# A change to a kernel

A Trainium2 kernel in raw Bass. Each change is traced through the code before it is run; then its result is given, and at the end why.

## The inputs

From the reference program:

~~~python
kernel_name = 'mk_gnn_resnorm_d2_gnn_r32_d3fb3a'
~~~

The reference program's inputs, by name, type and shape:

~~~text
x: float32 [3125, 128]
src: int32 [103125]
dst: int32 [103125]
edge_attr_64: float32 [103125, 64]
edge_weight: float32 [103125]
L1_gnn_W_node: float32 [128, 128]
L1_gnn_W_edge: float32 [128, 64]
L1_gnn_a: float32 [4, 96]
~~~

## The kernel

This version passes the check below. Parts that the changes do not touch are left out, as marked.

~~~python
from contextlib import ExitStack
import numpy as np
import concourse.bass as bass
from concourse import mybir
F32, BF16, I32 = mybir.dt.float32, mybir.dt.bfloat16, mybir.dt.int32
ALU, ACT = mybir.AluOpType, mybir.ActivationFunctionType
AX = mybir.AxisListType
P = 128
N, D, E, DE = 3125, 128, 103125, 64
H, HD = 4, 32
NB = -(-N // P)
NL = N - (NB - 1) * P
NP = NB * P
NT = -(-E // P)
EL = E - (NT - 1) * P
TR = 7
RW = TR * P
RF, RL = divmod(E, RW)
RR = RF + 1
TP = RR * TR
BT = 2 * NB + 1
BTP = BT + 1
HT = BTP // 2
SLOTS = P * NB * BT
REC = 8
SG = 62
SH = SG // 2
NG = NT // SG
assert NG * SG == NT and RR <= P and BT == 51 and HT == 26
LAYERS = 3
EPS = 1e-5
BANK = 512
BPB = BANK // P
RING = 5
assert NB % RING == 0
def banks_of(n):
    return [list(range(s, min(s + BPB, n))) for s in range(0, n, BPB)]
def build(nc, x, src, dst, edge_attr, edge_weight, w_node, w_edge, att, out):
    ctx = ExitStack()
    slots = nc.dram_tensor("slots", (SLOTS + P, REC), F32, kind="Internal").ap()
    adj = nc.dram_tensor("adj", (NB, P, NP), F32, kind="Internal").ap()
    with ctx:
        def sb(name, shape, dt, c=ctx):
            return c.enter_context(nc.sbuf_tensor(name, shape, dt))
        def sem(name):
            return ctx.enter_context(nc.semaphore(name))
        ident = sb("ident", [P, P], F32)
        identb = sb("identb", [P, P], BF16)
        ones = sb("ones", [P, P], F32)
# ... lines 50 to 54 left out
        acc = sb("acc", [P, NB, D], F32)
        rec = sb("rec", [P, TP, REC], F32)
        slot_i = sb("slot_i", [P, TP], I32)
        st_rec = sb("st_rec", [P, 2, SH, REC], F32)
        st_slot = sb("st_slot", [P, 2, SH], I32)
        acat = sb("acat", [P, 3, H], F32)
        wn = sb("wn", [P, D], F32)
        we2 = sb("we2", [P, 2, DE], F32)
        wext = sb("wext", [P, D + 2 * H], F32)
        wedge = sb("wedge", [P, 2 * H], F32)
        with ExitStack() as c:
            src_i, dst_i, w_r = sb("src_i", [P, RW], I32, c), sb("dst_i", [P, RW], I32, c), sb("w_r", [P, RW], F32, c)
            ti = sb("ti", [P, 2, RW], I32, c)
            srcb, dstb = sb("srcb", [P, RW], F32, c), sb("dstb", [P, RW], F32, c)
            src1, dst1 = sb("src1", [P, RW], F32, c), sb("dst1", [P, RW], F32, c)
            same = sb("same", [P, RW], F32, c)
            tmp = sb("tmp", [P, 4, RW], F32, c)
            rank = sb("rank", [P, RW], F32, c)
            lasts = sb("lasts", [P, NB], F32, c)
# ... lines 74 to 94 left out
        with ExitStack() as c:
# ... lines 96 to 109 left out
            msp = sb("msp", [P, 3, H], BF16, c)
            emn = sb("emn", [P, H], F32, c)
            me = sb("me", [P, BTP, H], F32, c)
            ex = sb("ex", [P, BTP, H + 1], F32, c)
            msg = sb("msg", [P, 2, BPB, D], F32, c)
            hsp = sb("hsp", [P, NB, 3, D + 2 * H], BF16, c)
        st = sb("st", [P, 4, NB], F32)
        hx = ablk[:, 0:2, :].rearrange("p r n -> p (r n)")[:, 0:NB * (D + 2 * H)].rearrange("p (b n) -> p b n", b=NB)
        bank = [ctx.enter_context(nc.psum_tensor(f"bank{i}", [P, BANK], F32)) for i in range(8)]
        names = """consts clears ld_idx ld_w ld_x zeroed ea0 ea1 first_ready base_ready ahead_bc
            ahead_ready base_ps wt_ps wt_sb eaT_ps eaT_sb se_ps se_free rec_se place_ready place_ps place_sb
            place_free rec_ready staged armed half0 half1 landed need_ready edge_done
            r3a r3b r3_free0 r3_free1 oh_ready oh_used0 row_ps row_free row_sb diag_ps row_add adj_out
            a0 a1 a2 a3 a4 a_used0 a_used1 a_used2 a_used3 a_used4 stage_sb stage_free lay_ps lay_sb lay_T cur_sb
            x1_ready x1T_ps x1T_sb h_ps h_sb h_split
            r6_in r6_free s6_ready tr_ps tr_sb at_ps at_sb atT_ps z_sb zT_ps zs_sb v_ps m_sb emn_sb mg_ps arg_sb ex_sb
            hg_ps msg_sb msg_used num_free y_sb outs rs_var rs_std""".split()
        s = {n: sem(n) for n in names}
        e_rows = lambda t: t[0:RF * RW].rearrange("(r w) -> r w", w=RW)
# ... lines 129 to 131 left out
        def _(sp):
# ... lines 133 to 136 left out
            for h in range(H):
                sp.dma_start(acat[h * HD:(h + 1) * HD, :, h], att[h, :].rearrange("(k d) -> d k", k=3),
                             allow_slow_non_contiguous=True).then_inc(s["ld_w"], 16)
            sp.dma_start(wn[:, :], w_node).then_inc(s["ld_w"], 16)
            for k in range(2):
                sp.dma_start(we2[:, k, :], w_edge).then_inc(s["ld_w"], 16)
            def load_attr(g, buf, tiles=SH, last=0):
                view = edge_attr[bass.ds(g * (SG * P), SG * P), :] if not last else None
                if view is not None:
                    view = view.rearrange("(k u p) d -> k p u d", k=2, p=P)
                    for k in range(2):
                        sp.dma_start(ea[:, buf, :, k, :], view[k]).then_inc(s[f"ea{buf}"], 16)
                else:
                    e0 = g * SG * P
                    sp.dma_start(ea[:, buf, :, 0, :], edge_attr[e0:e0 + SH * P, :].rearrange("(u p) d -> p u d", p=P))\
                        .then_inc(s[f"ea{buf}"], 16)
                    e0 += SH * P
                    sp.dma_start(ea[:, buf, 0:SH - 1, 1, :],
                                 edge_attr[e0:e0 + (SH - 1) * P, :].rearrange("(u p) d -> p u d", p=P))\
                        .then_inc(s[f"ea{buf}"], 16)
                    e0 += (SH - 1) * P
                    sp.dma_start(ea[0:EL, buf, SH - 1, 1, :], edge_attr[e0:E, :]).then_inc(s[f"ea{buf}"], 16)
            load_attr(0, 0)
            load_attr(1, 1)
# ... lines 161 to 165 left out
            sp.dma_start(xs[0:NL, NB - 1, :], x[(NB - 1) * P:N, :]).then_inc(s["ld_x"], 16)
            sp.dma_start(slots[0:SLOTS, :].rearrange("(p j t) f -> p j (t f)", p=P, j=NB),
                         zrec[:, :].rearrange("p (o n) -> p o n", o=1).broadcast_to([P, NB, BT * REC]))\
                .then_inc(s["zeroed"], 16)
            sp.dma_start(slots[SLOTS:SLOTS + P, :], zrec[:, 0:REC]).then_inc(s["zeroed"], 16)
            with sp.Fori(1, NG // 2) as g2:
                for buf in range(2):
                    sp.wait_ge(s["eaT_ps"], (g2 * 2 + (buf - 1)) * -(-SH // BPB))
                    load_attr(g2 * 2 + buf, buf)
            sp.wait_ge(s["eaT_ps"], (NG - 2) * -(-SH // BPB))
            load_attr(NG - 1, 0, last=1)
            sp.wait_ge(s["landed"], 2 * NG + 2)
            sp.wait_ge(s["edge_done"], 2)
            all_slots = slots[0:SLOTS, :].rearrange("(p t) f -> p (t f)", p=P)
            with sp.Fori(0, NB) as j:
                for c in range(2):
                    sp.wait_ge(s[f"r3_free{c}"], j)
                    n = HT if c == 0 else HT - 1
                    sp.dma_start(r3[:, c, 0:n, :].rearrange("p t f -> p (t f)"),
                                 all_slots[:, bass.ds(j * (BT * REC) + c * HT * REC, n * REC)])\
                        .then_inc(s["r3a" if c == 0 else "r3b"], 16)
            sp.wait_ge(s["adj_out"], 16 * NB)
            with sp.Fori(0, LAYERS * NB // RING) as r:
                for u in range(RING):
                    sp.wait_ge(s[f"a_used{u}"], r)
                    sp.dma_start(ablk[:, u, :], adj[bass.ds((r % (NB // RING)) * RING + u, 1), :, :]
                                 .rearrange("o p n -> (o p) n")).then_inc(s[f"a{u}"], 16)
            sp.wait_ge(s["h_split"], 1)
            with sp.Fori(0, NB) as j:
                sp.wait_ge(s["r6_free"], j)
                sp.dma_start(r6[:, 0:BT, :].rearrange("p t f -> p (t f)"),
                             all_slots[:, bass.ds(j * (BT * REC), BT * REC)]).then_inc(s["r6_in"], 16)
            sp.wait_ge(s["y_sb"], 1)
            sp.dma_start(out[0:(NB - 1) * P, :].rearrange("(b p) d -> p b d", p=P), cur[:, 0:NB - 1, :])\
                .then_inc(s["outs"], 16)
            sp.dma_start(out[(NB - 1) * P:N, :], cur[0:NL, NB - 1, :]).then_inc(s["outs"], 16)
            sp.wait_ge(s["outs"], 32)
        @block.gpsimd
        def _(pool):
            pool.memset(src_i[:, :], -1).then_inc(s["clears"], 1)
            pool.memset(dst_i[:, :], NP - 1).then_inc(s["clears"], 1)
            pool.memset(acat[:, :, :], 0.0).then_inc(s["clears"], 1)
            pool.memset(zrec[:, :], 0.0).then_inc(s["clears"], 1)
            c = s["consts"]
            pool.memset(w_r[:, :], 0.0).then_inc(c, 1)
            pool.memset(ident[:, :], 0.0).then_inc(c, 1)
            pool.memset(identb[:, :], 0.0).then_inc(c, 1)
            pool.memset(ones[:, :], 1.0).then_inc(c, 1)
            pool.memset(upper[:, :], 1.0).then_inc(c, 1)
            pool.memset(xs[:, NB - 1, :], 0.0).then_inc(c, 1)
            pool.memset(trash[:, 1:2], 1.0).then_inc(c, 1)
            pool.memset(zerob[:, :], 0.0).then_inc(c, 1)
            pool.memset(rec[:, :, 3:4], 0.0).then_inc(c, 1)
            pool.wait_ge(c, 9)
            pool.affine_select(out=ident[:, :], in_=ident[:, :], compare_op=ALU.not_equal, fill=1.0, base=0,
                               pattern=[[-1, P]], channel_multiplier=1).then_inc(c, 1)
            pool.affine_select(out=identb[:, :], in_=identb[:, :], compare_op=ALU.not_equal, fill=1.0, base=0,
                               pattern=[[-1, P]], channel_multiplier=1).then_inc(c, 1)
            pool.affine_select(out=upper[:, :], in_=upper[:, :], compare_op=ALU.is_ge, fill=0.0, base=-1,
                               pattern=[[1, P]], channel_multiplier=-1).then_inc(c, 1)
            pool.affine_select(out=trash[:, 1:2], in_=trash[:, 1:2], compare_op=ALU.is_ge, fill=0.0, base=EL - 1,
                               pattern=[[0, 1]], channel_multiplier=-1).then_inc(c, 1)
            pool.iota(trash[:, 0:1], pattern=[[0, 1]], base=SLOTS, channel_multiplier=1,
                      allow_small_or_imprecise_dtypes=True).then_inc(c, 1)
            pool.iota(iota_n[:, :], pattern=[[1, P]], base=1, channel_multiplier=0,
                      allow_small_or_imprecise_dtypes=True).then_inc(c, 1)
            pool.iota(iota_nt[:, :, :], pattern=[[1, P], [0, BTP]], base=1, channel_multiplier=0,
                      allow_small_or_imprecise_dtypes=True).then_inc(c, 1)
            pool.wait_ge(s["zeroed"], 32)
            pool.wait_ge(s["rec_ready"], 1)
            pool.wait_ge(s["rec_se"], NG)
            with pool.Fori(0, NG) as g:
                for k in range(2):
                    half = s[f"half{k}"]
                    pool.wait_ge(half, g * (16 * SH))
                    pool.sem_inc(s["landed"], 1)
                    pool.tensor_copy(st_rec[:, k, :, :], rec[:, bass.ds(g * SG + k * SH, SH), :]).then_inc(s["staged"], 1)
                    pool.tensor_copy(st_slot[:, k, :], slot_i[:, bass.ds(g * SG + k * SH, SH)]).then_inc(s["staged"], 1)
                    pool.wait_ge(s["staged"], g * 4 + (2 * k + 2))
                    pool.sem_inc(s["armed"], 1)
                    for u in range(SH):
                        pool.indirect_dma_start(
                            out=slots, out_offset=bass.IndirectOffsetOnAxis(ap=st_slot[:, k, u:u + 1], axis=0),
                            in_=st_rec[:, k, u, :], in_offset=None).then_inc(half, 16)
            for k in range(2):
                pool.wait_ge(s[f"half{k}"], NG * 16 * SH)
                pool.sem_inc(s["landed"], 1)
        @block.tensor
        def _(pe):
            pe.wait_ge(s["consts"], 16)
            pe.wait_ge(s["ld_w"], 16 * (H + 3))
            pe.transpose(bank[0][:, 0:D], wn[:, :], ident[:, :])
            pe.matmul(bank[1][:, 0:2 * H], wn[:, :], acat[:, 0:2, :].rearrange("p k h -> p (k h)"),
                      start=True, stop=True)
            pe.matmul(bank[2][:, 0:H], we2[:, :, :].rearrange("p k d -> p (k d)"), acat[:, 2, :],
                      start=True, stop=True).then_inc(s["wt_ps"], 1)
            pe.wait_ge(s["first_ready"], 1)
            pe.matmul(bank[3][:, 0:P], ones[:, :], diag[:, :], start=True, stop=True).then_inc(s["ahead_bc"], 1)
            pe.wait_ge(s["ahead_ready"], 1)
            pe.matmul(bank[4][:, 0:NB], ahead[:, :], lasts[:, :], start=True, stop=True).then_inc(s["base_ps"], 1)
            pe.wait_ge(s["wt_sb"], 1)
            chunks = [list(range(u, min(u + BPB, SH))) for u in range(0, SH, BPB)]
            NC = len(chunks)
            def group(g, buf, load_count):
                pe.wait_ge(s[f"ea{buf}"], load_count)
                for ci in range(NC + 1):
                    if ci < NC:
                        r = ci % 2
                        pe.wait_ge(s["eaT_sb"], g * NC + (ci - 1) if ci else g * NC - 0)
                        for k, u in enumerate(chunks[ci]):
                            m = pe.transpose(bank[5 + r][:, k * P:(k + 1) * P],
                                             ea[:, buf, u, :, :].rearrange("p k d -> p (k d)"), ident[:, :])
                        m.then_inc(s["eaT_ps"], 1)
                    if ci >= 1:
                        if ci == 1:
                            pe.wait_ge(s["rec_se"], g)
                        pe.wait_ge(s["eaT_sb"], g * NC + ci)
                        for k, u in enumerate(chunks[ci - 1]):
                            m = pe.matmul(bank[7][:, u * 2 * H:(u + 1) * 2 * H],
                                          eaT[:, (ci - 1) % 2, k * P:(k + 1) * P], wedge[:, :], start=True, stop=True)
                m.then_inc(s["se_ps"], 1)
            with pe.Fori(0, NG // 2) as g2:
                for buf in range(2):
                    group(g2 * 2 + buf, buf, (g2 + 1) * 32)
            group(NG - 1, 0, NG // 2 * 32 + 48)
            pe.wait_ge(s["place_ready"], 1)
            for n in range(4 * TR):
                f, b = n // TR, n % TR
                if n >= 2:
                    pe.wait_ge(s["place_sb"], n - 1)
                a = (rank, w_r, src1, dst1)[f]
                pe.transpose(bank[n % 2][:, 0:P], a[:, b * P:(b + 1) * P], ident[:, :]).then_inc(s["place_ps"], 1)
            groups = banks_of(NB)
            with pe.Fori(0, NB) as j:
                for i in range(NB):
                    if i % BPB == 0:
                        pe.wait_ge(s["row_free"], j * len(groups) + i // BPB)
                    n = 0
                    for t in (2 * i, 2 * i + 1):
                        c, u = divmod(t, HT)
                        if u == 0:
                            pe.wait_ge(s["oh_ready"], j * 2 + (c + 1))
                        for k in range(3):
                            m = pe.matmul(bank[i // BPB][:, i % BPB * P:(i % BPB + 1) * P], oh_d[:, c, :, u],
                                          oh_w[:, c, k, :, u], start=(n == 0), stop=(n == 5))
                            n += 1
                    if i == groups[i // BPB][-1]:
                        m.then_inc(s["row_ps"], 1)
                    elif 2 * i + 1 == HT - 1:
                        m.then_inc(s["oh_used0"], 1)
                pe.wait_ge(s["row_add"], j)
                for k in range(3):
                    m = pe.matmul(bank[7][:, 0:P], oh_d[:, 1, :, BT - 1 - HT], oh_w[:, 1, k, :, BT - 1 - HT],
                                  start=(k == 0), stop=(k == 2))
                m.then_inc(s["diag_ps"], 1)
            with pe.Fori(0, LAYERS) as l:
                pe.wait_ge(s["row_sb"], NB * len(groups))
                pe.wait_ge(s["cur_sb"], l * len(groups) + 1)
                for g, bs in enumerate(groups):
                    pe.matmul(bank[g][:, 0:len(bs) * P], zerob[:, 0:P], zerob[:, 0:len(bs) * P], start=True, stop=False)
                with pe.Fori(0, NB // RING) as r:
                    for u in range(RING):
                        pe.wait_ge(s[f"a{u}"], (l * (NB // RING) + r + 1) * 16)
                        pe.wait_ge(s["stage_sb"], l * NB + r * RING + (u + 1))
                        for g, bs in enumerate(groups):
                            w = len(bs) * P
                            m = pe.matmul(bank[g][:, 0:w], stage[:, u, :], ablk[:, u, g * BANK:g * BANK + w],
                                          start=False, stop=False)
                        m.then_inc(s[f"a_used{u}"], 1)
                for g, bs in enumerate(groups):
                    m = pe.matmul(bank[g][:, 0:len(bs) * P], zerob[:, 0:P], zerob[:, 0:len(bs) * P], start=False, stop=True)
                    m.then_inc(s["lay_ps"], 1)
                for g, bs in enumerate(groups):
                    pe.wait_ge(s["lay_sb"], l * len(groups) + (g + 1))
                    for k, b in enumerate(bs):
                        m = pe.transpose(bank[g][:, k * P:(k + 1) * P], curT[:, b * P:(b + 1) * P], ident[:, :])
# ... lines 342 to 347 left out
            W = D + 2 * H
            for b in range(NB):
                g, k = divmod(b, 3)
                if k == 0:
                    pe.wait_ge(s["x1T_sb"], len(groups))
                    if g >= 8:
                        pe.wait_ge(s["h_sb"], g - 7)
                m = pe.matmul(bank[g % 8][:, k * W:(k + 1) * W], curT[:, b * P:(b + 1) * P], wext[:, :],
                              start=True, stop=True)
                if k == 2 or b == NB - 1:
                    m.then_inc(s["h_ps"], 1)
            pe.wait_ge(s["h_split"], 1)
            NQ = BTP // BPB
            with pe.Fori(0, NB) as j:
                pe.wait_ge(s["num_free"], j)
                pe.wait_ge(s["s6_ready"], j + 1)
                for n in range(2 * NQ):
                    q, k = divmod(n, 2)
                    if n >= 4:
                        pe.wait_ge(s["tr_sb"], j * (2 * NQ) + (n - 3))
                    for v in range(BPB):
                        t = BPB * q + v
                        if k == 0:
                            m = pe.transpose(bank[n % 4][:, v * P:(v + 1) * P], d6[:, t, :], ident[:, :])
                        else:
                            m = pe.transpose(bank[n % 4][:, 0:BANK // 2].bitcast(BF16)[:, v * P:(v + 1) * P],
                                             s6[:, :, t], identb[:, :])
                    m.then_inc(s["tr_ps"], 1)
                for t in range(BT):
                    if t % BPB == 0:
                        pe.wait_ge(s["tr_sb"], j * (2 * NQ) + (2 * (t // BPB) + 2))
                    o = bank[4 + t // 40][:, t % 40 * 3 * H:(t % 40 + 1) * 3 * H]
                    hs = hsp[:, t // 2, :, :] if t < BT - 1 else hsp[:, bass.ds(j, 1), :, :].rearrange("p o k n -> p (o k) n")
# ... lines 381 to 404 left out
                for q in range(NQ + 1):
# ... lines 406 to 416 left out
                    if q >= 1:
                        pe.wait_ge(s["msg_sb"], j * NQ + q)
                        for v in range(BPB):
                            t = BPB * (q - 1) + v
                            if t < BT:
                                pe.matmul(bank[5][:, 0:D], d6[:, t, :], msg[:, (q - 1) % 2, v, :],
                                          start=(t == 0), stop=(t == BT - 1))
                                m = pe.matmul(bank[6][:, 0:H + 1], d6[:, t, :], ex[:, t, :],
                                              start=(t == 0), stop=(t == BT - 1))
                        m.then_inc(s["msg_used"], 1)
        @block.scalar
        def _(act):
            act.wait_ge(s["wt_ps"], 1)
            act.copy(wext[:, 0:D], bank[0][:, 0:D])
            act.copy(wext[:, D:D + 2 * H], bank[1][:, 0:2 * H])
            act.mul(wedge[:, :], ones[:, 0:2 * H], 0.0)
            act.drain()
            act.copy(wedge[0:DE, 0:H], bank[2][0:DE, 0:H])
            act.copy(wedge[DE:2 * DE, H:2 * H], bank[2][DE:2 * DE, 0:H])
            act.drain()
            act.nop().then_inc(s["wt_sb"], 1)
            NC = -(-SH // BPB)
            def group(g):
                for ci in range(NC):
                    act.wait_ge(s["eaT_ps"], g * NC + (ci + 1))
                    w = (min(SH, BPB * (ci + 1)) - BPB * ci) * P
                    act.copy(eaT[:, ci % 2, 0:w], bank[5 + ci % 2][:, 0:w]).then_inc(s["eaT_sb"], 1)
                act.wait_ge(s["se_ps"], g + 1)
                act.copy(rec[:, bass.ds(g * SG, SG), H:2 * H].rearrange("p (k u) f -> p u k f", k=2),
                         bank[7][:, 0:SH * 2 * H].rearrange("p (u k f) -> p u k f", k=2, f=H)).then_inc(s["rec_se"], 1)
            with act.Fori(0, NG // 2) as g2:
                for b in range(2):
                    group(g2 * 2 + b)
            group(NG - 1)
            act.nop().then_inc(s["edge_done"], 1)
            groups = banks_of(NB)
            with act.Fori(0, NB) as j:
                act.wait_ge(s["adj_out"], j * 16)
                for g, bs in enumerate(groups):
                    act.wait_ge(s["row_ps"], j * len(groups) + (g + 1))
                    act.copy(arow[:, g * BANK:g * BANK + len(bs) * P], bank[g][:, 0:len(bs) * P])
                    act.drain()
                    act.nop().then_inc(s["row_free"], 1)
                    act.nop().then_inc(s["row_sb"], 1)
                act.wait_ge(s["row_add"], j + 1)
                act.dma_start(adj[bass.ds(j, 1), :, :].rearrange("o p n -> (o p) n"), arow[:, :])\
                    .then_inc(s["adj_out"], 16)
            with act.Fori(0, LAYERS) as l:
                act.wait_ge(s["cur_sb"], l * len(groups) + 1)
                with act.Fori(0, NB // RING) as r:
                    for u in range(RING):
                        act.wait_ge(s[f"a_used{u}"], l * (NB // RING) + r)
                        act.copy(stage[:, u, :], cur[:, bass.ds(r * RING + u, 1), :].rearrange("p o n -> p (o n)"))\
                            .then_inc(s["stage_sb"], 1)
                for g, bs in enumerate(groups):
                    act.wait_ge(s["lay_ps"], l * len(groups) + (g + 1))
                    act.copy(curT[:, g * BANK:g * BANK + len(bs) * P], bank[g][:, 0:len(bs) * P]).then_inc(s["lay_sb"], 1)
            act.wait_ge(s["rs_var"], 1)
            act.activation(st[:, 2, :], st[:, 1, :], ACT.Sqrt).then_inc(s["rs_std"], 1)
            for g, bs in enumerate(groups):
                act.wait_ge(s["x1T_ps"], g + 1)
                act.copy(curT[:, g * BANK:g * BANK + len(bs) * P], bank[g][:, 0:len(bs) * P]).then_inc(s["x1T_sb"], 1)
            W = D + 2 * H
            for g in range(-(-NB // 3)):
                n = min(NB, 3 * g + 3) - 3 * g
                act.wait_ge(s["h_ps"], g + 1)
                act.copy(hx[:, 3 * g:3 * g + n, :].rearrange("p b n -> p (b n)"), bank[g % 8][:, 0:n * W]).then_inc(s["h_sb"], 1)
            act.wait_ge(s["h_split"], 1)
            NQ = BTP // BPB
            with act.Fori(0, NB) as j:
                act.wait_ge(s["num_free"], j)
                for n in range(2 * NQ):
                    q, k = divmod(n, 2)
                    act.wait_ge(s["tr_ps"], j * (2 * NQ) + (n + 1))
                    if k == 0:
                        act.copy(dT[:, BPB * q:BPB * (q + 1), :].rearrange("p t n -> p (t n)"), bank[n % 4][:, :])\
                            .then_inc(s["tr_sb"], 1)
                    else:
                        act.copy(sT[:, BPB * q:BPB * (q + 1), :].rearrange("p t n -> p (t n)"),
                                 bank[n % 4][:, 0:BANK // 2].bitcast(BF16)).then_inc(s["tr_sb"], 1)
                act.wait_ge(s["m_sb"], j + 1)
# ... lines 498 to 500 left out
            act.wait_ge(s["rs_var"], 2)
            act.activation(st[:, 2, :], st[:, 1, :], ACT.Sqrt).then_inc(s["rs_std"], 1)
        @block.vector
        def _(dve):
            def norm(dest, a, part):
                mean, var, std = st[:, 0, :], st[:, 1, :], st[:, 2, :]
                wide = lambda v: v.rearrange("p (b o) -> p b o", o=1).broadcast_to([P, NB, D])
# ... lines 508 to 516 left out
                dve.drain()
                dve.tensor_scalar(var, var, 1.0 / D, EPS, ALU.mult, ALU.add)
                dve.drain()
                dve.nop().then_inc(s["rs_var"], 1)
                dve.wait_ge(s["rs_std"], part)
                dve.reciprocal(st[:, 3, :], std)
                dve.drain()
                dve.tensor_tensor(dest, a, wide(st[:, 3, :]), ALU.mult)
                dve.drain()
            dve.wait_ge(s["ld_idx"], 64)
            dve.wait_ge(s["consts"], 16)
            dve.tensor_single_scalar(ti[:, 0, :], dst_i[:, :], 7, op=ALU.arith_shift_right)
            dve.tensor_single_scalar(ti[:, 1, :], src_i[:, :], 7, op=ALU.arith_shift_right)
            dve.drain()
            dve.tensor_copy(dstb[:, :], ti[:, 0, :])
            dve.tensor_copy(srcb[:, :], ti[:, 1, :])
            dve.drain()
            dve.tensor_scalar(diag[:, :], ident[:, :], dstb[:, 0:1], None, ALU.mult)
            dve.drain()
            dve.nop().then_inc(s["first_ready"], 1)
            dve.tensor_single_scalar(ti[:, 0, :], dst_i[:, :], P - 1, op=ALU.bitwise_and)
            dve.tensor_single_scalar(ti[:, 1, :], src_i[:, :], P - 1, op=ALU.bitwise_and)
# ... lines 539 to 554 left out
            dve.drain()
            dve.nop().then_inc(s["ahead_ready"], 1)
            dve.wait_ge(s["base_ps"], 1)
            dve.tensor_copy(base[:, :], bank[4][:, 0:NB])
# ... lines 559 to 592 left out
            dve.drain()
            dve.nop().then_inc(s["place_ready"], 1)
            for n in range(4 * TR):
                f, b = n // TR, n % TR
# ... lines 597 to 599 left out
            dve.drain()
            dve.tensor_copy(fix[:, 0:1], slot_i[:, NT - 1:NT])
            dve.drain()
            dve.tensor_tensor(fix[:, 1:2], fix[:, 0:1], trash[:, 0:1], ALU.subtract)
            dve.drain()
            dve.tensor_tensor(fix[:, 0:1], fix[:, 1:2], trash[:, 1:2], ALU.mult)
            dve.drain()
            dve.tensor_tensor(slot_i[:, NT - 1:NT], fix[:, 0:1], trash[:, 0:1], ALU.add)
            dve.drain()
            dve.nop().then_inc(s["rec_ready"], 1)
            dve.nop().then_inc(s["edge_done"], 1)
            dve.wait_ge(s["edge_done"], 2)
            dve.memset(r3[:, 1, HT - 1:HT, :], 0.0)
            iota_h = iota_nt[:, :, 0:HT]
            tall = lambda a: a.rearrange("p (o t) -> p o t", o=1).broadcast_to([P, P, HT])
            def one_hots(j, c):
                dve.wait_ge(s["r3a" if c == 0 else "r3b"], j * 16 + 16)
                r = r3[:, c, :, :]
                dve.tensor_copy(loc[:, c, 0, :], r[:, :, 1])
# ... lines 619 to 622 left out
                dve.drain()
                dve.nop().then_inc(s[f"r3_free{c}"], 1)
                dve.tensor_copy(wsp[:, c, 1, :], wres[:, c, 0, :])
                dve.drain()
                dve.tensor_tensor(wres[:, c, 1, :], wres[:, c, 0, :], wsp[:, c, 1, :], ALU.subtract)
                dve.drain()
                dve.tensor_copy(wsp[:, c, 2, :], wres[:, c, 1, :])
                dve.wait_ge(s["oh_used0" if c == 0 else "diag_ps"], j)
                dve.tensor_tensor(oh_s[:, c, :, :], iota_h, tall(loc[:, c, 0, :]), ALU.is_equal)
                dve.tensor_tensor(oh_d[:, c, :, :], iota_h, tall(loc[:, c, 1, :]), ALU.is_equal)
# ... lines 633 to 635 left out
                dve.drain()
                dve.nop().then_inc(s["oh_ready"], 1)
            def add_diagonal(j):
                dve.wait_ge(s["row_sb"], (j + 1) * len(banks_of(NB)))
                dve.wait_ge(s["diag_ps"], j + 1)
                a = arow[:, bass.ds(j * P, P)]
                dve.tensor_tensor(a, a, bank[7][:, 0:P], ALU.add)
                dve.drain()
                dve.nop().then_inc(s["row_add"], 1)
            one_hots(0, 0)
            one_hots(0, 1)
# ... lines 647 to 652 left out
            NGR = len(groups)
            dve.tensor_copy(cur[:, :, :], xs[:, :, :])
            dve.tensor_scalar(acc[:, :, :], xs[:, :, :], 2.0, None, ALU.mult)
            dve.drain()
            dve.nop().then_inc(s["cur_sb"], 1)
            for l in range(LAYERS):
                for g, bs in enumerate(groups):
# ... lines 660 to 664 left out
                    dve.drain()
                    dve.nop().then_inc(s["cur_sb"], 1)
            norm(cur[:, :, :], acc[:, :, :], 1)
            dve.nop().then_inc(s["x1_ready"], 1)
            dve.wait_ge(s["h_sb"], -(-NB // 3))
            for k in range(3):
# ... lines 671 to 680 left out
            dve.drain()
            dve.nop().then_inc(s["h_split"], 1)
            NQ = BTP // BPB
            RH = HT * H
            with dve.Fori(0, NB) as j:
# ... lines 686 to 693 left out
                dve.drain()
                dve.nop().then_inc(s["s6_ready"], 1)
                dve.wait_ge(s["at_ps"], j + 1)
                for lo, hi, b in ((0, 40, 4), (40, BT, 5)):
# ... lines 698 to 701 left out
                dve.drain()
                dve.nop().then_inc(s["r6_free"], 1)
                dve.scalar_tensor_tensor(out=sc[:, 0:BT, :], in0=sc2[:, 0:BT, :], scalar=0.2, in1=sc2[:, 0:BT, :],
                                         op0=ALU.mult, op1=ALU.max)
                dve.drain()
                dve.nop().then_inc(s["at_sb"], 1)
                dve.wait_ge(s["atT_ps"], j + 1)
                dve.tensor_copy(dlT[0:RH, :, :].rearrange("p k n -> p (k n)"), bank[6][0:RH, 2 * P:4 * P])
# ... lines 710 to 718 left out
                dve.drain()
                dve.nop().then_inc(s["z_sb"], 1)
                dve.wait_ge(s["zT_ps"], j + 1)
                dve.tensor_copy(zs[:, :, :].rearrange("p t h -> p (t h)"), bank[7][:, 0:BTP * H])
                dve.drain()
                dve.nop().then_inc(s["zs_sb"], 1)
                dve.wait_ge(s["v_ps"], j + 1)
                dve.tensor_reduce(mm[:, 0, :], bank[0][:, 0:BT * H].rearrange("p (t h) -> p h t", h=H), AX.X, ALU.max)
# ... lines 727 to 736 left out
                dve.drain()
                dve.nop().then_inc(s["m_sb"], 1)
                dve.wait_ge(s["mg_ps"], j + 1)
                for lo, hi, b in ((0, 40, 1), (40, BT, 2)):
# ... lines 741 to 744 left out
                dve.drain()
                dve.nop().then_inc(s["arg_sb"], 1)
                dve.wait_ge(s["ex_sb"], j + 1)
                for q in range(NQ):
# ... lines 749 to 752 left out
                    dve.tensor_tensor(
                        msg[:, q % 2, 0:n, :].rearrange("p t (h d) -> p t h d", h=H),
                        bank[3 + q % 2][:, 0:n * P].rearrange("p (t h d) -> p t h d", h=H, d=HD),
                        ex[:, BPB * q:BPB * q + n, 0:H].rearrange("p t (h o) -> p t h o", o=1).broadcast_to([P, n, H, HD]),
                        ALU.mult).then_inc(s["msg_sb"], 1)
                dve.wait_ge(s["msg_used"], (j + 1) * NQ)
                dve.wait_ge(s["emn_sb"], j + 1)
# ... lines 760 to 770 left out
                dve.drain()
                dve.nop().then_inc(s["num_free"], 1)
            dve.tensor_tensor(acc[:, :, :], acc[:, :, :], cur[:, :, :], ALU.add)
            dve.drain()
            norm(cur[:, :, :], acc[:, :, :], 2)
            dve.nop().then_inc(s["y_sb"], 1)
INPUTS = ["x", "src", "dst", "edge_attr_64", "edge_weight", "L1_gnn_W_node", "L1_gnn_W_edge", "L1_gnn_a"]
def kernel(**inputs):
# ... lines 779 to 782 left out
    for name in INPUTS:
        a = np.ascontiguousarray(inputs[name])
        arrays[f"in_{name}"] = a
        args.append(nc.dram_tensor(f"in_{name}", a.shape, mybir.dt.from_np(a.dtype), kind="ExternalInput").ap())
    out = nc.dram_tensor("out", (N, D), F32, kind="ExternalOutput").ap()
# ... lines 788 to 791 left out
~~~

## The check

Each version is built for the chip and then run in the instruction-level simulator with its race detector on. The run must end, and the outputs must be finite and agree with the reference within bounds. A version can fail by a data race, a semaphore race, a deadlock, NaN or inf, wrong values, a read of memory that it has not written, or a refusal by the build. The simulator fills memory that was never written with NaN and refuses most reads of bytes that still belong to an earlier tile.

## Change 1, to the kernel above

~~~diff
--- before.py
+++ after.py
@@ -114,11 +114,14 @@
             msg = sb("msg", [P, 2, BPB, D], F32, c)
             hsp = sb("hsp", [P, NB, 3, D + 2 * H], BF16, c)
         st = sb("st", [P, 4, NB], F32)
+        upto = sb("upto", [P, NB], F32)
+        need_f = sb("need_f", [P, NB], F32)
+        need = sb("need", [P, NB], I32)
         hx = ablk[:, 0:2, :].rearrange("p r n -> p (r n)")[:, 0:NB * (D + 2 * H)].rearrange("p (b n) -> p b n", b=NB)
         bank = [ctx.enter_context(nc.psum_tensor(f"bank{i}", [P, BANK], F32)) for i in range(8)]
         names = """consts clears ld_idx ld_w ld_x zeroed ea0 ea1 first_ready base_ready ahead_bc
             ahead_ready base_ps wt_ps wt_sb eaT_ps eaT_sb se_ps se_free rec_se place_ready place_ps place_sb
-            place_free rec_ready staged armed half0 half1 landed need_ready edge_done
+            place_free rec_ready staged armed half0 half1 landed need_ready upto_sb upto_ps edge_done
             r3a r3b r3_free0 r3_free1 oh_ready oh_used0 row_ps row_free row_sb diag_ps row_add adj_out
             a0 a1 a2 a3 a4 a_used0 a_used1 a_used2 a_used3 a_used4 stage_sb stage_free lay_ps lay_sb lay_T cur_sb
             x1_ready x1T_ps x1T_sb h_ps h_sb h_split
@@ -174,12 +177,13 @@
                     load_attr(g2 * 2 + buf, buf)
             sp.wait_ge(s["eaT_ps"], (NG - 2) * -(-SH // BPB))
             load_attr(NG - 1, 0, last=1)
-            sp.wait_ge(s["landed"], 2 * NG + 2)
+            sp.wait_ge(s["need_ready"], 1)
             sp.wait_ge(s["edge_done"], 2)
             all_slots = slots[0:SLOTS, :].rearrange("(p t) f -> p (t f)", p=P)
             with sp.Fori(0, NB) as j:
+                sp.wait_ge(s["landed"], sp.value_load(need[0:1, bass.ds(j, 1)], min_val=1, max_val=2 * NG))
                 for c in range(2):
-                    sp.wait_ge(s[f"r3_free{c}"], j)
+                    sp.wait_ge(s[f"r3_free{c}"], j + 1)
                     n = HT if c == 0 else HT - 1
                     sp.dma_start(r3[:, c, 0:n, :].rearrange("p t f -> p (t f)"),
                                  all_slots[:, bass.ds(j * (BT * REC) + c * HT * REC, n * REC)])\
@@ -187,12 +191,12 @@
             sp.wait_ge(s["adj_out"], 16 * NB)
             with sp.Fori(0, LAYERS * NB // RING) as r:
                 for u in range(RING):
-                    sp.wait_ge(s[f"a_used{u}"], r)
+                    sp.wait_ge(s[f"a_used{u}"], r + 1)
                     sp.dma_start(ablk[:, u, :], adj[bass.ds((r % (NB // RING)) * RING + u, 1), :, :]
                                  .rearrange("o p n -> (o p) n")).then_inc(s[f"a{u}"], 16)
             sp.wait_ge(s["h_split"], 1)
             with sp.Fori(0, NB) as j:
-                sp.wait_ge(s["r6_free"], j)
+                sp.wait_ge(s["r6_free"], j + 1)
                 sp.dma_start(r6[:, 0:BT, :].rearrange("p t f -> p (t f)"),
                              all_slots[:, bass.ds(j * (BT * REC), BT * REC)]).then_inc(s["r6_in"], 16)
             sp.wait_ge(s["y_sb"], 1)
@@ -233,25 +237,31 @@
                       allow_small_or_imprecise_dtypes=True).then_inc(c, 1)
             pool.wait_ge(s["zeroed"], 32)
             pool.wait_ge(s["rec_ready"], 1)
-            pool.wait_ge(s["rec_se"], NG)
-            with pool.Fori(0, NG) as g:
+            def scatter(g, k):
+                pool.tensor_copy(st_rec[:, k, :, :], rec[:, bass.ds(g * SG + k * SH, SH), :]).then_inc(s["staged"], 1)
+                pool.tensor_copy(st_slot[:, k, :], slot_i[:, bass.ds(g * SG + k * SH, SH)]).then_inc(s["staged"], 1)
+                pool.wait_ge(s["staged"], g * 4 + (2 * k + 2))
+                pool.sem_inc(s["armed"], 1)
+                for u in range(SH):
+                    pool.indirect_dma_start(
+                        out=slots, out_offset=bass.IndirectOffsetOnAxis(ap=st_slot[:, k, u:u + 1], axis=0),
+                        in_=st_rec[:, k, u, :], in_offset=None).then_inc(s[f"half{k}"], 16)
+            pool.wait_ge(s["rec_se"], 2)
+            for k in range(2):
+                scatter(0, k)
+            with pool.Fori(1, NG) as g:
+                pool.wait_ge(s["rec_se"], g + 2)
                 for k in range(2):
-                    half = s[f"half{k}"]
-                    pool.wait_ge(half, g * (16 * SH))
+                    pool.wait_ge(s[f"half{k}"], g * (16 * SH))
                     pool.sem_inc(s["landed"], 1)
-                    pool.tensor_copy(st_rec[:, k, :, :], rec[:, bass.ds(g * SG + k * SH, SH), :]).then_inc(s["staged"], 1)
-                    pool.tensor_copy(st_slot[:, k, :], slot_i[:, bass.ds(g * SG + k * SH, SH)]).then_inc(s["staged"], 1)
-                    pool.wait_ge(s["staged"], g * 4 + (2 * k + 2))
-                    pool.sem_inc(s["armed"], 1)
-                    for u in range(SH):
-                        pool.indirect_dma_start(
-                            out=slots, out_offset=bass.IndirectOffsetOnAxis(ap=st_slot[:, k, u:u + 1], axis=0),
-                            in_=st_rec[:, k, u, :], in_offset=None).then_inc(half, 16)
+                    scatter(g, k)
             for k in range(2):
                 pool.wait_ge(s[f"half{k}"], NG * 16 * SH)
                 pool.sem_inc(s["landed"], 1)
         @block.tensor
         def _(pe):
+            for u in range(RING):
+                pe.sem_inc(s[f"a_used{u}"], 1)
             pe.wait_ge(s["consts"], 16)
             pe.wait_ge(s["ld_w"], 16 * (H + 3))
             pe.transpose(bank[0][:, 0:D], wn[:, :], ident[:, :])
@@ -271,23 +281,22 @@
                 for ci in range(NC + 1):
                     if ci < NC:
                         r = ci % 2
-                        pe.wait_ge(s["eaT_sb"], g * NC + (ci - 1) if ci else g * NC - 0)
+                        if ci:
+                            pe.wait_ge(s["eaT_sb"], g * NC + (ci - 1))
                         for k, u in enumerate(chunks[ci]):
                             m = pe.transpose(bank[5 + r][:, k * P:(k + 1) * P],
                                              ea[:, buf, u, :, :].rearrange("p k d -> p (k d)"), ident[:, :])
                         m.then_inc(s["eaT_ps"], 1)
                     if ci >= 1:
                         if ci == 1:
-                            pe.wait_ge(s["rec_se"], g)
+                            pe.wait_ge(s["rec_se"], g + 1)
                         pe.wait_ge(s["eaT_sb"], g * NC + ci)
                         for k, u in enumerate(chunks[ci - 1]):
                             m = pe.matmul(bank[7][:, u * 2 * H:(u + 1) * 2 * H],
                                           eaT[:, (ci - 1) % 2, k * P:(k + 1) * P], wedge[:, :], start=True, stop=True)
                 m.then_inc(s["se_ps"], 1)
-            with pe.Fori(0, NG // 2) as g2:
-                for buf in range(2):
-                    group(g2 * 2 + buf, buf, (g2 + 1) * 32)
-            group(NG - 1, 0, NG // 2 * 32 + 48)
+            for buf in range(2):
+                group(buf, buf, 32)
             pe.wait_ge(s["place_ready"], 1)
             for n in range(4 * TR):
                 f, b = n // TR, n % TR
@@ -295,11 +304,17 @@
                     pe.wait_ge(s["place_sb"], n - 1)
                 a = (rank, w_r, src1, dst1)[f]
                 pe.transpose(bank[n % 2][:, 0:P], a[:, b * P:(b + 1) * P], ident[:, :]).then_inc(s["place_ps"], 1)
+            pe.wait_ge(s["upto_sb"], 1)
+            pe.matmul(bank[2][:, 0:NB], ones[:, :], upto[:, :], start=True, stop=True).then_inc(s["upto_ps"], 1)
+            with pe.Fori(1, NG // 2) as g2:
+                for buf in range(2):
+                    group(g2 * 2 + buf, buf, (g2 + 1) * 32)
+            group(NG - 1, 0, NG // 2 * 32 + 48)
             groups = banks_of(NB)
             with pe.Fori(0, NB) as j:
                 for i in range(NB):
                     if i % BPB == 0:
-                        pe.wait_ge(s["row_free"], j * len(groups) + i // BPB)
+                        pe.wait_ge(s["row_free"], j * len(groups) + (i // BPB + 1))
                     n = 0
                     for t in (2 * i, 2 * i + 1):
                         c, u = divmod(t, HT)
@@ -313,7 +328,7 @@
                         m.then_inc(s["row_ps"], 1)
                     elif 2 * i + 1 == HT - 1:
                         m.then_inc(s["oh_used0"], 1)
-                pe.wait_ge(s["row_add"], j)
+                pe.wait_ge(s["row_add"], j + 1)
                 for k in range(3):
                     m = pe.matmul(bank[7][:, 0:P], oh_d[:, 1, :, BT - 1 - HT], oh_w[:, 1, k, :, BT - 1 - HT],
                                   start=(k == 0), stop=(k == 2))
@@ -359,7 +374,7 @@
             pe.wait_ge(s["h_split"], 1)
             NQ = BTP // BPB
             with pe.Fori(0, NB) as j:
-                pe.wait_ge(s["num_free"], j)
+                pe.wait_ge(s["num_free"], j + 1)
                 pe.wait_ge(s["s6_ready"], j + 1)
                 for n in range(2 * NQ):
                     q, k = divmod(n, 2)
@@ -426,6 +441,8 @@
                         m.then_inc(s["msg_used"], 1)
         @block.scalar
         def _(act):
+            act.sem_inc(s["rec_se"], 1)
+            act.sem_inc(s["row_free"], len(banks_of(NB)))
             act.wait_ge(s["wt_ps"], 1)
             act.copy(wext[:, 0:D], bank[0][:, 0:D])
             act.copy(wext[:, D:D + 2 * H], bank[1][:, 0:2 * H])
@@ -451,21 +468,21 @@
             act.nop().then_inc(s["edge_done"], 1)
             groups = banks_of(NB)
             with act.Fori(0, NB) as j:
-                act.wait_ge(s["adj_out"], j * 16)
                 for g, bs in enumerate(groups):
                     act.wait_ge(s["row_ps"], j * len(groups) + (g + 1))
                     act.copy(arow[:, g * BANK:g * BANK + len(bs) * P], bank[g][:, 0:len(bs) * P])
                     act.drain()
                     act.nop().then_inc(s["row_free"], 1)
                     act.nop().then_inc(s["row_sb"], 1)
-                act.wait_ge(s["row_add"], j + 1)
+                act.wait_ge(s["row_add"], j + 2)
                 act.dma_start(adj[bass.ds(j, 1), :, :].rearrange("o p n -> (o p) n"), arow[:, :])\
                     .then_inc(s["adj_out"], 16)
+                act.wait_ge(s["adj_out"], j * 16 + 16)
             with act.Fori(0, LAYERS) as l:
                 act.wait_ge(s["cur_sb"], l * len(groups) + 1)
                 with act.Fori(0, NB // RING) as r:
                     for u in range(RING):
-                        act.wait_ge(s[f"a_used{u}"], l * (NB // RING) + r)
+                        act.wait_ge(s[f"a_used{u}"], l * (NB // RING) + r + 1)
                         act.copy(stage[:, u, :], cur[:, bass.ds(r * RING + u, 1), :].rearrange("p o n -> p (o n)"))\
                             .then_inc(s["stage_sb"], 1)
                 for g, bs in enumerate(groups):
@@ -484,7 +501,7 @@
             act.wait_ge(s["h_split"], 1)
             NQ = BTP // BPB
             with act.Fori(0, NB) as j:
-                act.wait_ge(s["num_free"], j)
+                act.wait_ge(s["num_free"], j + 1)
                 for n in range(2 * NQ):
                     q, k = divmod(n, 2)
                     act.wait_ge(s["tr_ps"], j * (2 * NQ) + (n + 1))
@@ -523,6 +540,8 @@
                 dve.drain()
                 dve.tensor_tensor(dest, a, wide(st[:, 3, :]), ALU.mult)
                 dve.drain()
+            for n in ("r3_free0", "r3_free1", "r6_free", "row_add", "num_free"):
+                dve.sem_inc(s[n], 1)
             dve.wait_ge(s["ld_idx"], 64)
             dve.wait_ge(s["consts"], 16)
             dve.tensor_single_scalar(ti[:, 0, :], dst_i[:, :], 7, op=ALU.arith_shift_right)
@@ -607,6 +626,17 @@
             dve.tensor_tensor(slot_i[:, NT - 1:NT], fix[:, 0:1], trash[:, 0:1], ALU.add)
             dve.drain()
             dve.nop().then_inc(s["rec_ready"], 1)
+            for i in range(NB):
+                dve.tensor_scalar(tmp[:, i % 2, :], dstb[:, :], float(i), 0.0, ALU.is_le, ALU.add,
+                                  accum_out=upto[:, i:i + 1])
+                dve.drain()
+            dve.nop().then_inc(s["upto_sb"], 1)
+            dve.wait_ge(s["upto_ps"], 1)
+            dve.tensor_scalar(need_f[:, :], bank[2][:, 0:NB], 1.0 / (SH * P), 1.0, ALU.mult, ALU.add)
+            dve.drain()
+            dve.tensor_scalar(need[:, :], need_f[:, :], float(2 * NG), None, ALU.min)
+            dve.drain()
+            dve.nop().then_inc(s["need_ready"], 1)
             dve.nop().then_inc(s["edge_done"], 1)
             dve.wait_ge(s["edge_done"], 2)
             dve.memset(r3[:, 1, HT - 1:HT, :], 0.0)
~~~

### Trace

1. Hunks in order.
- New SBUF tensors `upto`, `need_f` (F32, 100 B each) and `need` (I32, 100 B), allocated on `ctx` beside `st`, after the `with ExitStack() as c` scopes. New semaphores `upto_sb`, `upto_ps`.
- SP: the wait for all of `landed` becomes `need_ready` plus a per-row wait on a loaded `need[0, j]`. The waits on `r3_free`, `a_used`, `r6_free` move up by one.
- Pool: `scatter(g, k)`; group 0 is peeled; `rec_se` is waited per group.
- PE: five `a_used` pre-increments; waits on `rec_se`, `row_free`, `row_add` and `num_free` shifted; edge groups 2 to 12 moved after placement; a new matmul into `bank[2]`.
- ACT: pre-increments of `rec_se` and `row_free`; `adj_out` wait moved to the loop end; `row_add` wait is `j + 2`.
- DVE: five pre-increments; 25 counting ops through `tmp` and `dstb`; `need` computed; `need_ready`.

2. Constants: NB = 25, NT = 806, NG = 13, SH = 31, SG = 62, 31*128 = 3968 edges per half group. RF = 115, RL = 85, RR = 116.

3. Does `landed` count halves in edge order? Group 0 issues both halves without incrementing. At g = 1, k = 0, `half0 >= 496` gives landed 1; k = 1 gives 2. At g = 12 the count reaches 24, and the tail gives 26 = 2*NG. Thus landed = n means halves 0 to n-1 are in DRAM. The largest `need` is capped at 26, so no row waits for an unreachable count.

4. Is `need` large enough? For c edges the requirement is ceil(c/3968). The code makes c/3968 + 1 and converts it. Truncation gives floor + 1, never below the ceiling. Nearest rounding of x + 1 is also never below ceil(x): 2.3 gives 3, 2.6 gives 4. Padding in `dst_i` is NP - 1, block 24, so it enters only i = 24: 114688/3968 + 1 = 29.9, clipped to 26. This needs edges ordered by dst block; `lasts`, `ahead` and the first-of-row broadcast fit that order, but the lines that compute `lasts` and `ahead` are left out.

5. New operands: `tensor_scalar` with `is_le`, then ADD and `accum_out`, is an SBUF form with a drain behind each op. `ones` times `upto` is F32 [128,128] by [128,25] into 100 bytes of `bank[2]`. DVE reads one PSUM input. `value_load` reads one I32 on partition 0. These are legal forms.

6. `bank[2]`: ACT read it for `wedge`; PE passed `wt_sb` before. The next PE write is row j = 0, group 2, behind `oh_ready`, which DVE increments after its `need_f` read. Closed by `pe.wait_ge(s["oh_ready"], ...)`.

7. The removed wait at ci = 0: group g-1 ended with ci = 8 waiting `eaT_sb >= (g-1)*8 + 8`. So banks 5 and 6 are both drained at g*8. For ci = 2 the wait is g*8 + 1, which frees bank 5. The removed wait was redundant.

8. Shifted counters. `rec_se` begins at 1: PE group 0 waits 1, group 1 waits 2 after ACT group 0. Pool at g = 12 waits 14 = 1 + 13. `row_free` begins at 7: j = 0 waits 1 to 7, j = 1 waits 8 to 14, each released by an ACT copy. `row_add` begins at 1: PE diagonal j waits j + 1, DVE makes it j + 2, ACT waits j + 2. `a_used` begins at 1; SP waits r + 1 and ACT waits l*5 + r + 1, with r = 14 last at 15 = 1 + 14. `num_free`, `r6_free` and `r3_free` shift alike. No count is off.

9. Deadlock through the moved groups? PE does groups 0 and 1, then waits `place_ready`, which DVE reaches after `base_ps`, already issued. DVE then needs `place_ps`, and `upto_ps` follows `upto_sb`. SP's load for group 2 waits `eaT_ps >= 8`, met by group 0. Pool needs `rec_ready` before scattering, and DVE increments that before waiting for `upto_ps`. ACT needs only `eaT_ps` and `se_ps`. No cycle.

10. `adj_out`: ACT waits 16(j+1) after its own DMA, before the next `arow` copy, and DVE adds only after `row_sb` of the next row. Closed by `act.wait_ge(s["adj_out"], j * 16 + 16)`.

11. SP now reads `slots` while later scatters run. Row j's cells hold only dst block j, whose edges are in the halves counted by `need`; other in-flight rows differ in address. Zeroing is behind `pool.wait_ge(s["zeroed"], 32)`, before any `landed`. How a race check bounds an indirect output the Trainium skill does not say.

12. Where do `upto`, `need_f` and `need` live? `src_i`, `dst_i`, ... `tmp` are entered in a `with ExitStack() as c`, which has closed. A closed SBUF tensor is deallocated, and the scopes exist so that phases share bytes. The new tensors follow `st` (400 B) in that freed area. If allocation restarts at the first scope's base, `upto` is near base+400, `need_f` base+500, `need` base+600, all inside `src_i` (3584 B).

13. Is that harmful for the counting phase? `src_i` was last read by DVE for `ti[:, 1, :]` in the printed lines, long before. `tmp` and `dstb` lie far beyond. So writing `upto` and `need` there is safe at that time.

14. Is it harmful in the row phase? `need` is read by SP at every j from 0 to 24, while `r3`, `oh_s`, `oh_d`, `oh_w`, `arow` are live. Sizes: oh tensors about 66 KB if BF16, `arow` 12.8 KB, `ablk` 64000 B, `iota_nt` 13 KB, and `acc`, `cur`, `xs`, `curT`, `rec` about 77 KB. Together over 230 KB against about 208 KB usable, so `ablk` and the one-hot tensors must share bytes through scopes. A row-phase scope starting at the same base covers base+600. Its declarations are left out, so the exact neighbour is not shown.

15. Follow that at j = 1. DVE's `one_hots`, an ACT copy to `arow`, or SP's own `r3` DMA writes the bytes of `need`. SP's only guards are `landed` and, afterwards, `r3_free`; `need_ready` was passed once. Nothing orders later `value_load` reads against those writes. `st` survives such sharing because its printed uses are in the two `norm` calls, outside the row phase; `need` is used within it.

16. Weighing: counters, banks, `need` arithmetic and ordering all close. The remaining fault is the lifetime of `need`: placed in bytes freed by scopes and read while a scope is live. It would most likely be met first as an unordered write against SP's read, before a garbage count could stall SP. It rests on the scope layout, partly unseen, so a pass stays possible; then the riskiest access would be the early `slots` read, closed by `sp.wait_ge(s["landed"], ...)`. The forecast is a data race.

Verdict before the run: it fails with a data race (chance of passing: 42 in 100).

### Result

The version read memory that it had not written, or went out of bounds.

~~~text
RuntimeError: Attempt to read data for sbuf tensor need (id: 80) accessed memory that's potentially conflicting with
  - r3 (line 44, 
~~~

## Trying a fix

Steps 12 to 15 found this: `need`, id 80 in the message, is declared after scopes that have closed, and the conflicting tensor named is `r3`, live in the row phase. The message is cut after line 44. `need` must own bytes outside the scopes.

~~~diff
--- before.py
+++ after.py
@@ -63,4 +63,5 @@
         wext = sb("wext", [P, D + 2 * H], F32)
         wedge = sb("wedge", [P, 2 * H], F32)
+        need = sb("need", [P, NB], I32)
         with ExitStack() as c:
             src_i, dst_i, w_r = sb("src_i", [P, RW], I32, c), sb("dst_i", [P, RW], I32, c), sb("w_r", [P, RW], F32, c)
@@ -117,5 +118,4 @@
         upto = sb("upto", [P, NB], F32)
         need_f = sb("need_f", [P, NB], F32)
-        need = sb("need", [P, NB], I32)
         hx = ablk[:, 0:2, :].rearrange("p r n -> p (r n)")[:, 0:NB * (D + 2 * H)].rearrange("p (b n) -> p b n", b=NB)
         bank = [ctx.enter_context(nc.psum_tensor(f"bank{i}", [P, BANK], F32)) for i in range(8)]
~~~

Declared beside `wedge`, before the first scope, `need` shares no bytes with `r3`. `upto` and `need_f` may stay: their last reads precede `need_ready` and every write to `r3`. The new cost is 100 bytes per partition, plus padding, under every scope; the peak is not printed. The early reads of `slots` beside running scatters may show a hidden fault, and that is the larger risk. Chance of passing: 66 in 100.

The patched version failed with a data race.

~~~text
PsumBankConflict: PSUM bank conflict (core 0): PE WRITE(bank7) and the earlier Activation READ(bank7) both use PSUM bank 7, partitions 0-31, and nothing orders them: the earlier instruction is Activation instruction #122 and engine PE is only synchronized with Activation instructions through #121. Two engines may not access one 2048-byte PSUM bank within the same 32-partition quadrant at the same time, reads included and whether or not their bytes overlap (here partitions 0-127 on Activation and 0-127 on PE): the bank is one single-ported RAM per partition and the hardware does not arbitrate. On trn2 the NEFF runs to completion and NRT reports TRAINIUM_NC_ERROR_TYPE_PSUM_COLLISION (NRT_EXEC_COMPLETED_WITH_ERR, code 1004), a colliding read can return corrupted data and a colliding Activation or DVE write is mostly dropped; measured for every pairing of a PE write, an Activation read or write and a DVE read or write in one block, clean across quadrants and across banks. Order the two with a semaphore wait, or put them on different banks. (neuron-cc's scheduler fences such pairs, in a p
~~~

### A second try, on top of the first

The first fault is gone; one that it hid now shows. Activation #122 is likely the last `rec` copy: five copies and multiplies, then 13 groups of nine copies, make 122. It reads bank 7. PE's next bank 7 write is the diagonal matmul of row 0; `row_add` is already 1. ACT's `edge_done` nop has no drain before it, so PE, through DVE and `oh_ready`, knows only #121. The old kernel also ran the order through Pool's `rec_se` wait for NG, `landed` and SP's `r3` loads. Change 1's wait on `need` lets row 0 start before that. PE needs completion of the last copy: `rec_se` at NG + 1 = 14, waited before the row loop. Banks 5 and 6 are covered by PE's `eaT_sb` wait. The message's end is cut.

~~~diff
--- before.py
+++ after.py
@@ -311,4 +311,5 @@
                     group(g2 * 2 + buf, buf, (g2 + 1) * 32)
             group(NG - 1, 0, NG // 2 * 32 + 48)
+            pe.wait_ge(s["rec_se"], NG + 1)
             groups = banks_of(NB)
             with pe.Fori(0, NB) as j:
~~~

ACT's pre-increment and its 13 copies bring `rec_se` to exactly 14, so PE waits until the last read of bank 7 has completed. ACT's last copy needs only PE's `se_ps`, issued before this wait, so no cycle forms. Banks 0 to 6 are already ordered. The remaining risk is later in the run: `slots` reads beside scatters, or another order that formerly rested on the full `landed` wait. Chance of passing: 76 in 100.

The patched version passed the check.

The runs confirm both repairs in the simulator (not run on a chip): the ownership refusal went, then the bank 7 conflict. Both faults are cured. "`need` must own bytes outside the scopes" is too strong: bytes unclaimed while it is read suffice. The second try's "through DVE and `oh_ready`" is not needed for #121: PE has the last `eaT` copy from its own `eaT_sb` wait. The scopes after the first, with the declaration of `r3`, are left out, so that `upto` and `need_f` may stay rests on the run that passed. The `rec_se` wait also holds row 0's work in banks 0 to 6, which does not need it. A drain before ACT's `edge_done` nop would be another place to mend; it was not run.

## Why change 1 failed

Most reads of bytes that another tensor claims are refused; the rule comes from the message and the stated check. Before the change no SBUF tensor declared after the scopes was used in the row phase: `st` serves only the two `norm` calls.

The second fault has its own rule. Two engines may not use one PSUM bank in the same quadrant without an order between them, and the increment of a trailing nop, with no drain or wait for the copy between the two, is not the completion of the copy before it. Before the change, Pool's `pool.wait_ge(s["rec_se"], NG)` stood before every scatter, and so before every row.

A chip has no ownership check. By the code, record data landing in `need` would become wait targets, so a row could be read too early or SP could stall. That was not run.

The trace in hindsight. Steps 12 to 15 reached the first cause. The wrong step is 16, "most likely be met first as an unordered write against SP's read". It assumed that the race detector would speak before the ownership check. The check as stated also refuses "most reads of bytes that still belong to an earlier tile", and two names over the same bytes with interleaved uses is that case.

Step 15 listed three writers and did not single one out. The printed SP loop points to one: `value_load` and the `r3` load stand in one loop body, and the next trip's `value_load` comes before its wait on `r3_free`. DVE's `dve.memset(r3[:, 1, HT - 1:HT, :], 0.0)` also writes `r3`, and the step did not list it; the message is cut and does not tell which access had claimed the bytes. Step 15's account of `st` holds.

Step 16 also says that the banks close, and the second run refutes that for `bank[7]`. Step 6 followed only `bank[2]`, and no step asked what else the removed wait on `rec_se` for all NG groups had ordered. The Trainium skill's page on PSUM says that an increment on a trailing nop is not a completion signal, so `act.nop().then_inc(s["edge_done"], 1)` could not take its place. The recounted figures in steps 2, 4, 7 and 8 hold.

To carry over. When a change adds an SBUF tensor after scoped allocations have closed, compare its life, from first write to last read, with the life of every scoped tensor that may share its bytes. If the lives interleave, expect the ownership refusal, as here, or a race report. When a change weakens a wait for all of something, list every bank and buffer that the old wait also ordered, and find for each another order that rests on completion.
